# A change to a kernel

A Trainium2 kernel in raw Bass. Each change is traced through the code before it is run; then its result is given, and at the end why.

## The inputs

From the reference program:

~~~python
kernel_name = 'mk_seq_preln_d1_jaxref_r8_72e79f'
~~~

The reference program's inputs, by name, type and shape:

~~~text
L0_attn_x: float32 [2, 1024, 128]
L0_attn_W_attn: float32 [128, 384]
L0_attn_b_attn: float32 [384]
L0_attn_W_proj: float32 [128, 128]
L0_attn_b_proj: float32 [128]
L0_ffn_Wg: float32 [8, 128]
L0_ffn_W1: float32 [8, 512, 128]
L0_ffn_b1: float32 [8, 512]
L0_ffn_Wo: float32 [128, 256]
L0_ffn_bo: float32 [128]
~~~

## The kernel

This version passes the check below. Parts that the changes do not touch are left out, as marked.

~~~python
import concourse.bass as bass
from concourse import mybir
# ... lines 3 to 9 stand in the diff
AX = mybir.AxisListType
P = 128
B, T, C = 2, 1024, 128
H, DH = 16, 8
WIN, POOLED, LEVELS = 64, 8, 4
NB = T // WIN
GH = 4
NG = H // GH
UNITS = B * NG
# ... lines 19 to 30 stand in the diff
C_PADMASK = C_BAND + WIN
C_POOLW = C_PADMASK + NB * LK
C_DEN = C_POOLW + 1
C_IOTA = C_DEN + GH * DH
C_NONPAD = C_IOTA + E
C_ONES = C_NONPAD + NB * LK
C_SEL = C_ONES + P
C_HEAD = C_SEL + 2
C_COLS = C_HEAD + GH
def shape_constants(np):
# ... lines 41 to 47 stand in the diff
    weight = POOLED * 2.0 ** ((np.arange(P) % LK) // POOLED)
    c[:, C_POOLW] = weight
    for j in range(GH):
        c[j * LK:(j + 1) * LK, C_DEN + j * DH:C_DEN + (j + 1) * DH] = weight[:LK, None]
# ... lines 52 to 55 left out
    for r in range(2 * GH):
        c[SR + r, C_HEAD + r % GH] = 1.0
    return c
GENERAL = {"bias", "xT", "qk", "kp", "v", "pv", "guard", "shiftT", "proj", "w1", "w2", "x2T", "gatelog", "hidT", "y"}
ACT_LAST = {"v", "hidT"}
# ... lines 61 to 71 stand in the diff
        if k % 4 == 1 and norms:
# ... lines 73 to 122 stand in the diff
                s.append(("y", t - 1))
    return s + [("hidT", B * TT - 1), ("y", B * TT - 1)]
SCHEDULE = schedule()
# ... lines 126 to 128 left out
SCORE_BANKS = 3
HID_BANKS = 5
P_RING = 4
# ... lines 132 to 137 stand in the diff
        def sb(name, shape, dt=F32):
            return ctx.enter_context(nc.sbuf_tensor(name, shape, dt))
        def sem(name):
# ... lines 141 to 148 stand in the diff
        bv_hi = sb("bv_hi", [2, C], F32R)
        bv_lo = sb("bv_lo", [2, C])
        xres = sb("xres", [P, B * TT, C])
        xnorm = sb("xnorm", [P, B * TT, C])
        attT = sb("attT", [P, T])
        denom = sb("denom", [P, T])
# ... lines 155 to 178 left out
        qst = [sb(f"qst{i}", [P, T], F32R) for i in range(2)]
        qmk = [sb(f"qmk{i}", [P, GH, T], F32R) for i in range(2)]
        kst = [sb(f"kst{i}", [P, PAD + T], F32R) for i in range(2)]
        pks = sb("pks", [SR, NB * LK], F32R)
        pkm = [sb(f"pkm{i}", [P, NB, GH, LK], F32R) for i in range(2)]
        vaug = [sb(f"vaug{i}", [P, NB // 2, GH, WIN]) for i in range(2)]
        work = sb("work", [P, P_RING * 512 + 2 * NB * WIN])
        prob = [work[:, i * 512:(i + 1) * 512].rearrange("p (c j q) -> p c j q", c=2, j=GH) for i in range(P_RING)]
# ... lines 187 to 194 stand in the diff
        rstd = sb("rstd", [P, TT])
        nhalf = sb("nhalf", [P, TT])
        w1_stage = [xpool[:, :, :, :].rearrange("p (t a) l k -> p t (a l k)", t=4), kpool[:, :].rearrange("p (t c) -> p t c", t=4),
                    xnorm[:, 0:4, :], xnorm[:, 4:8, :]]
# ... lines 199 to 207 left out
        x2T = [(xT_hi, xT_lo), (kst[0], kst[1])]
        glog = sb("glog", [P, TT, E])
        gtop = sb("gtop", [P, TT, 8])
        gidx = sb("gidx", [P, TT, 8], U32)
        gidx_f = sb("gidx_f", [P, TT, TOPK])
        gexp = sb("gexp", [P, TT, E])
        gsel = sb("gsel", [P, 2, TT, E])
        gsum = sb("gsum", [P, 4, TT])
        comb = sb("comb", [P, B * TT, E])
        csum = sb("csum", [P, B * TT])
# ... lines 218 to 224 left out
        def gen_bank(step):
            return bank[5 + GEN_AT[step] % GEN_BANKS]
        x_in = [sem(f"x_in{b}") for b in range(3)]
# ... lines 228 to 233 stand in the diff
        wqkv_ready = sem("wqkv_ready")
        gen_full = sem("gen_full")
        gen_hi = sem("gen_hi")
        gen_dve = sem("gen_dve")
        gen_act = sem("gen_act")
        veps_ready, rstd_ready, xn_ready, ln2_ready = sem("veps_ready"), sem("rstd_ready"), sem("xn_ready"), sem("ln2_ready")
        xb_ready = sem("xb_ready")
        pool_ready, shift_ready = sem("pool_ready"), sem("shift_ready")
        qst_in = [sem(f"qst_in{i}") for i in range(2)]
        kst_in = [sem(f"kst_in{i}") for i in range(2)]
        qmk_in = [sem(f"qmk_in{i}") for i in range(2)]
        pkm_in = [sem(f"pkm_in{i}") for i in range(2)]
        shift_in = [sem(f"shift_in{i}") for i in range(2)]
        pks_in = sem("pks_in")
        score_full, exp_done, out_done, norm_done, vaug_ready = (sem(n) for n in ("score_full", "exp_done", "out_done", "norm_done", "vaug_ready"))
        w1_fixed = sem("w1_fixed")
        gl_ready, gsub_ready, gexp_ready, comb_ready = (sem(n) for n in ("gl_ready", "gsub_ready", "gexp_ready", "comb_ready"))
        hid_full, sig_done, hid_done, acc_done = (sem(n) for n in ("hid_full", "sig_done", "hid_done", "acc_done"))
        out_sent = [sem(f"out_sent{i}") for i in range(2)]
        dve_step, pool_step = sem("dve_step"), sem("pool_step")
        def wait_gen_done(eng, step):
            kind = step[0] in ACT_LAST
            n = sum((s[0] in ACT_LAST) == kind for s in GEN[:GEN_AT[step] + 1])
            eng.wait_ge(gen_act if kind else gen_dve, n)
        def wait_gen_full(eng, step):
            eng.wait_ge(gen_full, GEN_AT[step] + 1)
        def wait_gen_hi(eng, step):
            eng.wait_ge(gen_hi, sum(s[0] in ACT_FIRST for s in GEN[:GEN_AT[step] + 1]))
# ... lines 262 to 268 stand in the diff
            xv = x_d.rearrange("b (t p) c -> b p t c", p=P)
            sp.dma_start(xres[:, 0:TT // 2, :], xv[0, :, 0:TT // 2, :]).then_inc(x_in[0], 16)
            sp.dma_start(const[:, :], const_d).then_inc(const_in, 16)
            sp.dma_start(xres[:, TT // 2:TT, :], xv[0, :, TT // 2:TT, :]).then_inc(x_in[1], 16)
            sp.dma_start(xres[:, TT:2 * TT, :], xv[1]).then_inc(x_in[2], 16)
            sp.dma_start(wproj[:, :], wproj_d).then_inc(late_in, 16)
            sp.dma_start(bproj_b[:, :], bproj_d.partition_broadcast(P)).then_inc(late_in, 16)
            sp.dma_start(bo_b[:, :], bo_d.partition_broadcast(P)).then_inc(late_in, 16)
            sp.dma_start(wo_raw[:, :], wo_d).then_inc(late_in, 16)
            sp.dma_start(wg_raw[:, :], wg_d).then_inc(late_in, 16)
            def move(dst, src):
                return sp.dma_start(dst.bitcast(F32), src.bitcast(F32))
            def load_w1(n):
                sp.dma_start(w1_stage[n % STAGES], w1_d[n].rearrange("(t p) c -> p t c", p=P)).then_inc(w1_in[n % STAGES], 16)
            def load_stacks(u):
                b, g, s = u // NG, u % NG, u % 2
                rows = slice(g * GH * DH, (g + 1) * GH * DH)
                wait_gen_done(sp, ("qk", b, 0, 1))
                if u < 2:
                    sp.wait_ge(zero_ready, 1 + u)
                else:
                    sp.wait_ge(score_full, (u - 2) * SPU + 2)
                for n, src in enumerate((q_hi, q_hi, q_lo)):
                    move(qst[s][n * 32:(n + 1) * 32, :], src[rows, :]).then_inc(qst_in[s], 16)
                if u:
                    wait_unit_loads(sp, u - 1, PKM)
                wait_gen_done(sp, ("kp", b))
                for n, src in enumerate((kpool_hi, kpool_lo, kpool_hi)):
                    move(pks[n * 32:(n + 1) * 32, :], src[rows, :]).then_inc(pks_in, 16)
                sp.wait_ge(pks_in, 48 * (u + 1))
                for j in range(GH):
                    move(pkm[s][j:SR:GH, :, j, :], pks[j:SR:GH, :].rearrange("p (c k) -> p c k", k=LK)).then_inc(pkm_in[s], 16)
            def load_local(u):
                g, s = u % NG, u % 2
                rows = slice(g * GH * DH, (g + 1) * GH * DH)
                if u >= 2:
                    sp.wait_ge(score_full, (u - 1) * SPU)
                for n, src in enumerate((k_hi, k_lo, k_hi)):
                    move(kst[s][n * 32:(n + 1) * 32, PAD:], src[rows, :]).then_inc(kst_in[s], 16)
                wait_unit_loads(sp, u, QST)
                for j in range(GH):
                    move(qmk[s][j:SR:GH, j, :], qst[s][j:SR:GH, :]).then_inc(qmk_in[s], 16)
# ... lines 311 to 339 stand in the diff
            for t in range(B * TT):
                wait_gen_done(sp, ("y", t))
                sp.dma_start(out_d[t // TT, (t % TT) * P:(t % TT + 1) * P, :], yout[t % 2][:, :]).then_inc(out_sent[t % 2], 16)
            for i in range(2):
                sp.wait_ge(out_sent[i], 16 * B * TT // 2)
        @block.gpsimd
        def _(gp):
            steps = [0]
            def then(ins):
                steps[0] += 1
# ... lines 350 to 357 stand in the diff
                gp.wait_ge(late_in, 80)
                gp.tensor_tensor(xres[:, b * TT:(b + 1) * TT, :], xres[:, b * TT:(b + 1) * TT, :],
                                 bproj_b[:, :].unsqueeze(1).broadcast_to([P, TT, C]), ALU.add).then_inc(xb_ready, 1)
            def values_of(hu):
                u, h = hu // 2, hu % 2
                b, g = u // NG, u % NG
                if hu == 0 or hu == UNITS:
                    for n in range(2):
                        wait_gen_done(gp, ("v", b, n))
                if hu >= 2:
                    gp.wait_ge(out_done, 4 * (hu - 1))
# ... lines 369 to 373 left out
            def blank_keys(i):
                then(gp.memset(pkm[i][:, :, :, :].bitcast(F32), 0.0))
                then(gp.memset(kst[i][:, 0:PAD].bitcast(F32), 0.0))
                then(gp.memset(kst[i][SR:SR + 2, :].bitcast(F32), 1.0))
                for j in range(GH):
                    then(gp.tensor_copy(pkm[i][SR:SR + 2 * GH, :, j, :],
                                        const[SR:SR + 2 * GH, C_HEAD + j:C_HEAD + j + 1].unsqueeze(2).broadcast_to([2 * GH, NB, LK])))
# ... lines 381 to 390 stand in the diff
                then(gp.memset(vaug[i][:, :, :, :], 0.0))
                for j in range(GH):
                    ins = gp.memset(vaug[i][:, :, j, 32 + j * DH:32 + (j + 1) * DH], 1.0)
# ... lines 394 to 400 left out
            n_ln = 2
            def fix_w1(n):
                st = w1_stage[n % STAGES]
                wait_gen_done(gp, ("bias",))
                gp.wait_ge(w1_in[n % STAGES], 16 * (n // STAGES + 1))
                then(gp.tensor_tensor(st[:, :, 0:C - 1], st[:, :, 0:C - 1], st[:, :, C - 1:C].broadcast_to([P, 4, C - 1]), ALU.subtract))
                gp.tensor_copy(st[:, :, C - 1:C], b1_col[:, 4 * n:4 * n + 4].unsqueeze(2)).then_inc(w1_fixed, 1)
            adds = 0
            for step in SCHEDULE:
                if step[0] == "norm":
# ... lines 411 to 429 stand in the diff
                    then(gp.memset(wg_raw[:, C - 1:C], 0.0))
                    for n in range(STAGES):
                        fix_w1(n)
                elif step[0] == "w1" and step[1] >= STAGES:
                    fix_w1(step[1])
                elif step[0] == "hidden" and step[2] > 0:
                    _, t, e = step
                    gp.wait_ge(hid_done, t * E + e + 1)
                    if e > 1:
                        gp.wait_ge(acc_done, adds)
                    adds += 1
                    gp.tensor_tensor(gacc[t % 2][:, :], gacc[t % 2][:, :], gtmp[(adds - 1) % TMP_RING][:, :], ALU.add).then_inc(acc_done, 1)
        @block.scalar
        def _(act):
# ... lines 444 to 448 left out
            for step in SCHEDULE:
                kind = step[0]
                if kind == "xT":
                    _, b, n = step
# ... lines 453 to 456 left out
                elif kind == "qk":
                    _, b, t, n = step
# ... lines 459 to 464 left out
                    act.activation(arena[:, 2 * t, 512 * n:512 * (n + 1)], gen_bank(step)[:, :], ACT.Identity,
                                   bias=bias_col[:, t:t + 1]).then_inc(gen_hi, 1)
                elif kind == "v":
                    _, b, n = step
# ... lines 469 to 480 left out
                elif kind == "x2T":
                    _, b, n = step
                    wait_gen_full(act, step)
                    act.activation(x2T[b][0][:, PAD + 512 * n:PAD + 512 * (n + 1)], gen_bank(step)[:, :], ACT.Copy).then_inc(gen_hi, 1)
                elif kind == "score":
                    _, u, i = step
                    act.wait_ge(score_full, sc + 1)
                    if i < 2:
                        if u >= 2:
                            act.wait_ge(out_done, 8 * (u - 1))
                        act.activation(probp[u % 2][:, 8 * i:8 * (i + 1), :],
                                       bank[sc % SCORE_BANKS][:, :].rearrange("p (c q) -> p c q", q=WIN), ACT.Exp).then_inc(exp_done, 1)
                    else:
                        if lo >= P_RING:
                            act.wait_ge(out_done, lo - P_RING + 1)
                        act.activation(prob[lo % P_RING][:, :, :, :],
                                       bank[sc % SCORE_BANKS][:, :].rearrange("p (c j q) -> p c j q", c=2, j=GH), ACT.Exp).then_inc(exp_done, 1)
                        lo += 1
                    sc += 1
                elif kind == "norm":
                    _, u, h = step
                    hu, rows, cols = 2 * u + h, slice(32 * (u % NG), 32 * (u % NG + 1)), slice(512 * h, 512 * (h + 1))
                    act.wait_ge(out_done, 4 * (hu + 1))
                    if u == NG and h == 0:
# ... lines 505 to 511 stand in the diff
                    act.wait_ge(hid_full, hn + 1)
                    if hn == 0:
                        act.wait_ge(out_done, 8 * UNITS)
                    if hn >= SIG_RING:
                        act.wait_ge(hid_done, hn - SIG_RING + 1)
                    act.activation(sig[hn % SIG_RING][:, :], bank[hn % HID_BANKS][:, HID:2 * HID], ACT.Sigmoid).then_inc(sig_done, 1)
# ... lines 518 to 526 left out
        def _(dve):
            steps = [0]
            def then(ins):
                steps[0] += 1
# ... lines 531 to 556 stand in the diff
                return ap.rearrange("p (g d j) -> p g d j", g=NG, j=GH)
            def weights():
                dve.memset(xT_hi[:, 0:PAD].bitcast(F32), 0.0)
# ... lines 560 to 563 left out
                dve.tensor_scalar(by_row(wqkv[:, 0:C]), by_d(wattn[:, 0:C]), QSCALE, None, ALU.mult)
                dve.tensor_copy(by_row(wqkv[:, C:2 * C]), by_d(wattn[:, C:2 * C]))
                then(dve.tensor_copy(wqkv[:, 2 * C:3 * C], wattn[:, 2 * C:3 * C]))
                then(dve.tensor_copy(wqkv_hi[:, :], wqkv[:, :]))
# ... lines 568 to 583 stand in the diff
                    bk = gen_bank(step)
                    (wait_gen_hi if kind in ACT_FIRST else wait_gen_full)(dve, step)
                if kind == "bias":
                    dve.tensor_copy(bias_col[:, :], bk[:, 0:2])
                    dve.tensor_copy(b1_col[:, :], bk[:, P:P + 4 * E]).then_inc(gen_dve, 1)
# ... lines 589 to 592 left out
                elif kind == "stat":
                    _, b, n = step
# ... lines 595 to 598 left out
                elif kind == "xT":
                    _, b, n = step
                    if b:
                        dve.wait_ge(pool_ready, b)
                    cols = slice(PAD + 512 * n, PAD + 512 * (n + 1))
# ... lines 604 to 622 left out
                elif kind == "qk":
                    _, b, t, n = step
                    cols = slice(512 * n, 512 * (n + 1))
# ... lines 626 to 635 left out
                elif kind == "pv":
# ... lines 637 to 643 left out
                    for ci in range(4):
                        src = slice(ci * LK, (ci + 1) * LK)
# ... lines 646 to 650 left out
                elif kind == "guard":
                    _, u, m = step
# ... lines 653 to 660 left out
                    dve.tensor_reduce(mx[WIN:P, :, :], sc[WIN:P, :, 1, :, 0, :], AX.X, ALU.max).then_inc(gen_dve, 1)
                elif kind == "shift":
                    u = step[1]
# ... lines 664 to 682 stand in the diff
                    tiles = slice(b * TT + 4 * n, b * TT + 4 * n + 4)
# ... lines 684 to 693 stand in the diff
                    dve.tensor_tensor(w1T_lo[:, step[1], :], bk[:, :], w1T_hi[:, step[1], :].bitcast(F32), ALU.subtract).then_inc(gen_dve, 1)
                elif kind == "w2":
                    dve.tensor_copy(woT[:, :, :], bk[:, 0:HID].rearrange("p (a c) -> p a c", a=2))
                    then(dve.tensor_copy(wgT[:, :], bk[:, HID:HID + E]))
                    then(dve.tensor_copy(wgT_hi[:, :], wgT[:, :]))
                    dve.tensor_tensor(wgT_lo[:, :], wgT[:, :], wgT_hi[:, :].bitcast(F32), ALU.subtract).then_inc(gen_dve, 1)
                elif kind == "x2T":
                    _, b, n = step
                    cols = slice(PAD + 512 * n, PAD + 512 * (n + 1))
                    dve.tensor_tensor(x2T[b][1][:, cols], bk[:, :], x2T[b][0][:, cols].bitcast(F32), ALU.subtract).then_inc(gen_dve, 1)
# ... lines 704 to 733 stand in the diff
                    if e == 0:
                        if t >= 2:
                            wait_gen_full(dve, ("hidT", t - 2))
# ... lines 737 to 742 left out
                    dve.scalar_tensor_tensor(dst[:, :], bank[hn % HID_BANKS][:, 0:HID], comb[:, t, e:e + 1], sig[hn % SIG_RING][:, :],
                                             ALU.mult, ALU.mult).then_inc(hid_done, 1)
# ... lines 745 to 754 left out
        def _(pe):
# ... lines 756 to 761 left out
            for step in SCHEDULE:
                kind = step[0]
                if kind in GENERAL:
                    bk = gen_bank(step)
# ... lines 766 to 773 left out
                elif kind == "xT":
                    _, b, n = step
                    pe.wait_ge(xn_ready, 2 * b + n + 1)
# ... lines 777 to 780 left out
                elif kind == "qk":
                    _, b, t, n = step
                    pe.wait_ge(xt_ready, 2 * b + n + 1)
                    cols = slice(PAD + 512 * n, PAD + 512 * (n + 1))
                    ins = split3(bk[:, :], (wq, wk)[t], (xT_hi[:, cols], xT_lo[:, cols]))
                elif kind == "kp":
                    pe.wait_ge(pool_ready, step[1] + 1)
                    ins = split3(bk[:, :], wk, tuple(x[:, :, :].rearrange("p c k -> p (c k)") for x in (xpool_hi, xpool_lo)))
                elif kind == "v":
                    _, b, n = step
                    pe.wait_ge(cst_ready, 1)
                    pe.wait_ge(xt_ready, 2 * b + n + 1)
                    for i in range(4):
                        t = 4 * n + i
                        rows = slice(PAD + t * P, PAD + (t + 1) * P)
                        out = bk[:, i * C:(i + 1) * C]
                        split3(out, (xT_hi[:, rows], xT_lo[:, rows]), wv, stop=False)
                        ins = pe.matmul(out, rows2[:, NB * LK:NB * LK + P], bv2[:, :], start=False, stop=True)
                elif kind == "pv":
                    b = step[1]
                    for i in range(4):
                        out = bk[:, i * C:(i + 1) * C]
                        split3(out, tuple(x[:, 4 * i:4 * i + 4, :].rearrange("p c k -> p (c k)") for x in (xpool_hi, xpool_lo)), wv, stop=False)
                        ins = pe.matmul(out, rows2[:, 4 * i * LK:4 * (i + 1) * LK], bv2[:, :], start=False, stop=True)
                elif kind == "guard":
                    _, u, m = step
                    wait_unit_loads(pe, u, QST, PKM)
                    for i in range(2):
                        t = 2 * m + i
                        ins = pe.matmul(bk[:, i * 256:(i + 1) * 256], qst[u % 2][0:SR, t * P:(t + 1) * P],
# ... lines 811 to 817 stand in the diff
                    pe.wait_ge(late_in, 80)
                    for i in range(4):
                        t = 4 * n + i
                        ins = pe.matmul(bk[:, i * C:(i + 1) * C], attT[:, t * P:(t + 1) * P], wproj[:, :], start=True, stop=True)
                elif kind == "w1":
                    pe.wait_ge(w1_fixed, step[1] + 1)
                    if step[1] == 0:
                        wait_unit_loads(pe, UNITS - 1, QST, KST)
                        wait_unit_loads(pe, UNITS - 2, QST, KST)
                    for i in range(4):
                        ins = pe.transpose(bk[:, i * P:(i + 1) * P], w1_stage[step[1] % STAGES][:, i, :], ident)
                elif kind == "w2":
                    pe.wait_ge(w1_fixed, STAGES)
# ... lines 831 to 833 left out
                elif kind == "x2T":
                    _, b, n = step
# ... lines 836 to 855 left out
                elif kind == "score":
                    _, u, i = step
                    s = u % 2
                    out = bank[sc % SCORE_BANKS]
                    if sc >= SCORE_BANKS:
                        pe.wait_ge(exp_done, sc - SCORE_BANKS + 1)
                    if i == 0:
                        wait_unit_loads(pe, u, SHIFT)
                    if i < 2:
                        for k in range(8):
                            c = 8 * i + k
                            ins = pe.matmul(out[:, k * WIN:(k + 1) * WIN], pkm[s][0:SR + 2 * GH, c, :, :].rearrange("p j k -> p (j k)"),
                                            qst[s][0:SR + 2 * GH, c * WIN:(c + 1) * WIN], start=True, stop=True)
# ... lines 869 to 886 stand in the diff
                            pe.wait_ge(norm_done, hu - 1)
                    if k == 0 and u % NG == 0:
                        wait_gen_done(pe, ("pv", u // NG))
# ... lines 890 to 897 left out
                elif kind == "hidden":
                    _, t, e = step
# ... lines 900 to 917 left out
def kernel(**inputs):
# ... lines 919 to 923 left out
    for name in _INS:
        a = np.ascontiguousarray(inputs[name])
        arrays[name] = a
        args.append(nc.dram_tensor(name, a.shape, mybir.dt.from_np(a.dtype), kind="ExternalInput").ap())
    arrays["shape_constants"] = shape_constants(np)
    args.append(nc.dram_tensor("shape_constants", (P, C_COLS), F32, kind="ExternalInput").ap())
    args.append(nc.dram_tensor("out", (B, T, C), F32, kind="ExternalOutput").ap())
# ... lines 931 to 933 left out
~~~

## The check

Each version is built for the chip and then run in the instruction-level simulator with its race detector on. The run must end, and the outputs must be finite and agree with the reference within bounds. A version can fail by a data race, a semaphore race, a deadlock, NaN or inf, wrong values, a read of memory that it has not written, or a refusal by the build. The simulator fills memory that was never written with NaN and refuses most reads of bytes that still belong to an earlier tile. The race detector takes semaphore waits and drains, with what follows from them, as order. Queue order serves between TensorE's matmuls and transposes, except in the row-tile case below; on another engine it does not order a compute instruction's write after an earlier compute instruction's read, whatever the distance. It also counts as data races, when nothing orders them, two engines on one PSUM bank and 32-partition quadrant, reads included; two matmuls from different row tiles of one tiling mode into one bank and quadrant; and two Pool instructions in which different Q7 cores both read or both write the same 16 partitions, the cores being counted from each operand's start partition. A wait on an engine's compute instruction covers its earlier compute instructions. Most reads of SBUF or PSUM bytes last written under another tensor's name are refused, padding included.

## Change 1, to the kernel above

~~~diff
--- before.py
+++ after.py
@@ -3,7 +3,6 @@
 from contextlib import ExitStack
 F32 = mybir.dt.float32
 F32R = mybir.dt.float32r
-BF16 = mybir.dt.bfloat16
 U32 = mybir.dt.uint32
 ALU = mybir.AluOpType
 ACT = mybir.ActivationFunctionType
@@ -19,12 +18,12 @@
 LK = LEVELS * POOLED
 TT = T // P
 SLOTS = 3
-SR = SLOTS * GH * DH
+HR = GH * DH
+SR = SLOTS * HR
 E, HID = 8, 256
 TOPK = 2
 LN_EPS, GATE_EPS = 1e-5, 1e-9
 QSCALE = 1.0 / float(DH) ** 0.5
-MASKED = -1.0e30
 PAD = WIN
 C_IDENT = 0
 C_BAND = C_IDENT + P
@@ -41,7 +40,7 @@
     c = np.zeros((P, C_COLS), np.float32)
     c[:, C_IDENT:C_IDENT + P] = np.eye(P)
     key, qry = np.arange(P)[:, None], np.arange(WIN)[None, :]
-    c[:, C_BAND:C_BAND + WIN] = np.where((key > qry) & (key <= qry + WIN), 0.0, MASKED)
+    c[:, C_BAND:C_BAND + WIN] = np.where((key > qry) & (key <= qry + WIN), np.inf, 0.0)
     blk, lev = np.arange(NB)[:, None, None], np.arange(LEVELS)[None, :, None]
     real = np.broadcast_to(blk >= 2 ** lev, (NB, LEVELS, POOLED)).reshape(-1)
     c[:, C_PADMASK:C_PADMASK + NB * LK] = real
@@ -61,11 +60,13 @@
 ACT_FIRST = {"xT", "qk", "w1", "x2T"}
 SPU = 2 + NB // 2
 def schedule():
-    s = [("stat", 0, 0), ("weights",), ("apply", 0, 0), ("stat", 0, 1), ("xT", 0, 0), ("apply", 0, 1), ("bias",), ("xT", 0, 1)]
-    s += [("qk", 0, t, n) for t in range(2) for n in range(2)] + [("pool", 0), ("constants",), ("kp", 0)]
-    s += [("v", 0, 0), ("v", 0, 1), ("pv", 0)]
+    s = [("stat", 0, 0), ("stat", 0, 1), ("weights",), ("apply", 0, 0), ("xT", 0, 0), ("apply", 0, 1), ("bias",), ("xT", 0, 1)]
+    s += [("qk", 0, t, n) for n in range(2) for t in range(2)] + [("pool", 0), ("kp", 0), ("constants",)]
+    s += [("pv", 0), ("v", 0, 0), ("v", 0, 1)]
     s += [("guard", 0, m) for m in range(4)] + [("shift", 0), ("shiftT", 0)]
-    local, norms = [], []
+    unmasked, local, norms = [], [], []
+    def mask():
+        s.append(("mask",) + unmasked.pop(0))
     def attend():
         u, k = local.pop(0)
         s.append(("out", u, k))
@@ -73,50 +74,52 @@
             s.append(norms.pop(0))
         if k % 4 == 3:
             norms.append(("norm", u, k // 4))
+    beside = {
+        0: {0: [("stat", 1, 0)], 1: [("apply", 1, 0)], 2: [("stat", 1, 1)], 3: [("apply", 1, 1)]},
+        NG - 2: {3: [("xT", 1, 0)], 4: [("xT", 1, 1)], 5: [("pool", 1)], 6: [("qk", 1, 0, 0), ("qk", 1, 1, 0)],
+                 7: [("qk", 1, 0, 1), ("qk", 1, 1, 1)], 8: [("kp", 1)]},
+        NG - 1: {7: [("v", 1, 0)], 8: [("v", 1, 1)]},
+        NG: {4: [("div", 0, 0)], 5: [("div", 0, 1), ("proj", 0, 0)], 6: [("proj", 0, 1)], 8: [("stat2", 0, 0)], 9: [("apply2", 0, 0)]},
+        NG + 1: {0: [("stat2", 0, 1)], 3: [("apply2", 0, 1)], 5: [("x2T", 0, 0)], 7: [("x2T", 0, 1)]},
+        NG + 2: {8: [("w2",)], 9: [("gatelog", 0)]},
+        NG + 3: {0: [("gate", 0, 0)], 1: [("gate", 0, 1)], 3: [("gate", 0, 2)], 5: [("gate", 0, 3)]}}
+    for i in range(E):
+        beside[UNITS - 1].setdefault(i + 1, []).append(("w1", i))
     for u in range(UNITS):
-        last_b0, last = u == NG - 1, u == UNITS - 1
         for i in range(SPU):
             s.append(("score", u, i))
+            if unmasked:
+                mask()
             if i >= 2:
                 local.append((u, i - 2))
+                unmasked.append((u, i - 2))
             if len(local) > 2:
                 attend()
-            if u == 0:
-                s += {0: [("stat", 1, 0)], 1: [("apply", 1, 0)], 2: [("stat", 1, 1)], 3: [("apply", 1, 1)]}.get(i, [])
-            if last_b0:
-                s += {0: [("xT", 1, 0), ("xT", 1, 1)], 1: [("qk", 1, 0, 0), ("qk", 1, 0, 1)], 2: [("qk", 1, 1, 0)],
-                      3: [("qk", 1, 1, 1), ("pool", 1)], 4: [("kp", 1)], 8: [("v", 1, 0)], 9: [("v", 1, 1)]}.get(i, [])
-            elif not last:
-                first = 4 if u == 0 else 1
+            s += beside.get(u, {}).get(i, [])
+            if u + 1 < UNITS:
+                first = 4 if u == 0 else 3 if u == NG - 1 else 1
                 if first <= i < first + 4:
                     s.append(("guard", u + 1, i - first))
                 if i == first + 3:
                     s.append(("shift", u + 1))
                 if i == first + 5:
                     s.append(("shiftT", u + 1))
-            if u == NG:
-                s += {5: [("ln2", 0, 0)], 6: [("ln2", 0, 1)], 7: [("x2T", 0, 0)], 8: [("x2T", 0, 1)]}.get(i, [])
-            if u == NG + 1 and i == 8:
-                s.append(("w2",))
-            if u == NG + 2:
-                s += {7: [("gatelog", 0)], 8: [("gate", 0)]}.get(i, [])
-            if last and i >= 1:
-                s += [("w1", i - 1)] if i < E else [("w1", E - 1)] if i == E else []
-        if last_b0 or last:
+        if u % NG == NG - 1:
+            mask()
+            if u == NG - 1:
+                s.append(("pv", 1))
             while local:
                 attend()
             s += norms
             norms.clear()
-            s += [("div", u // NG, 0), ("div", u // NG, 1)]
-        if last_b0:
-            s += [("guard", u + 1, m) for m in range(4)] + [("shift", u + 1), ("pv", 1)]
-            s += [("shiftT", u + 1), ("proj", 0, 0), ("proj", 0, 1)]
-    extra = {(0, 4): [("proj", 1, 0)], (0, 5): [("proj", 1, 1)], (1, 0): [("ln2", 1, 0)], (1, 2): [("ln2", 1, 1)],
-             (1, 5): [("x2T", 1, 0)], (2, 0): [("x2T", 1, 1)], (2, 2): [("gatelog", 1)], (2, 4): [("gate", 1)]}
+    s += [("div", 1, 0), ("div", 1, 1)]
+    beside = {(0, 4): [("proj", 1, 0)], (0, 5): [("proj", 1, 1)], (0, 6): [("stat2", 1, 0)], (1, 0): [("apply2", 1, 0)],
+              (1, 2): [("stat2", 1, 1)], (1, 6): [("apply2", 1, 1)], (2, 1): [("x2T", 1, 0)], (2, 6): [("x2T", 1, 1)],
+              (3, 2): [("gatelog", 1)], (3, 6): [("gate", 1, 0)], (4, 2): [("gate", 1, 1)], (4, 6): [("gate", 1, 2)], (5, 2): [("gate", 1, 3)]}
     for t in range(B * TT):
         for e in range(E):
             s.append(("hidden", t, e))
-            s += extra.get((t, e), [])
+            s += beside.get((t, e), [])
             if t and e == 3:
                 s.append(("hidT", t - 1))
             if t and e == 5:
@@ -132,6 +135,7 @@
 SIG_RING = 3
 TMP_RING = 4
 STAGES = 4
+LN_TILES = TT // 2
 def build(nc, x_d, wattn_d, battn_d, wproj_d, bproj_d, wg_d, w1_d, b1_d, wo_d, bo_d, const_d, out_d):
     ctx = ExitStack()
     with ctx:
@@ -141,8 +145,7 @@
             return ctx.enter_context(nc.semaphore(name))
         const = sb("const", [P, C_COLS])
         ident = const[:, C_IDENT:C_IDENT + P]
-        ident_bf = sb("ident_bf", [P, P], BF16)
-        band_bf = sb("band_bf", [P, WIN], BF16)
+        band = const[:, C_BAND:C_BAND + WIN]
         rows2 = sb("rows2", [2, NB * LK + P], F32R)
         bv2 = sb("bv2", [2, C], F32R)
         bv_raw = sb("bv_raw", [2, C])
@@ -187,8 +190,8 @@
         probp = [work[:, P_RING * 512 + i * T:P_RING * 512 + (i + 1) * T].rearrange("p (c q) -> p c q", q=WIN) for i in range(2)]
         lmax = sb("lmax", [P, TT, GH, LEVELS])
         nshift = sb("nshift", [P, GH, TT])
-        nshift_hi = sb("nshift_hi", [GH * TT, P], F32R)
-        nshift_lo = sb("nshift_lo", [GH * TT, P], F32R)
+        nshift_parts = sb("nshift_parts", [P, 2, GH, TT], F32R)
+        nshiftT = sb("nshiftT", [2 * GH * TT, P], F32R)
         stats = sb("stats", [P, TT, 6])
         mv = sb("mv", [P, TT, 2])
         veps = sb("veps", [P, TT])
@@ -228,6 +231,7 @@
         const_in, wattn_in, late_in = sem("const_in"), sem("wattn_in"), sem("late_in")
         w1_in = [sem(f"w1_in{i}") for i in range(STAGES)]
         cst_ready = sem("cst_ready")
+        mask_done = sem("mask_done")
         xt_ready = sem("xt_ready")
         div_done = sem("div_done")
         zero_ready = sem("zero_ready")
@@ -262,7 +266,7 @@
         def wait_unit_loads(eng, u, *sems):
             for pair, n in sems:
                 eng.wait_ge(pair[u % 2], 16 * n * (u // 2 + 1))
-        QST, KST, QMK, PKM, SHIFT = (qst_in, 3), (kst_in, 3), (qmk_in, 4), (pkm_in, 4), (shift_in, 4)
+        QST, KST, QMK, PKM, SHIFT = (qst_in, 3), (kst_in, 3), (qmk_in, 4), (pkm_in, 4), (shift_in, 2)
         block = ctx.enter_context(nc.Block())
         @block.sync
         def _(sp):
@@ -311,29 +315,36 @@
             def load_shift(u):
                 s = u % 2
                 wait_gen_done(sp, ("shiftT", u))
-                for n, src in enumerate((nshift_hi, nshift_lo)):
-                    move(qmk[s][SR + n:SR + n + 1, :, :].rearrange("p j (i q) -> p (j i) q", q=P), src[:, :])\
-                      .then_inc(shift_in[s], 16)
-                    move(qst[s][SR + n * GH:SR + (n + 1) * GH, :].rearrange("p (i q) -> p i q", q=P), src[:, :])\
-                      .then_inc(shift_in[s], 16)
+                move(qmk[s][SR:SR + 2, :, :], nshiftT[:, :]).then_inc(shift_in[s], 16)
+                move(qst[s][SR:SR + 2 * GH, :], nshiftT[:, :]).then_inc(shift_in[s], 16)
+            load_stacks(0)
+            load_local(0)
             for u in range(UNITS):
-                if u % NG == 0:
-                    load_stacks(u)
-                    load_local(u)
-                if (u + 1) % NG:
-                    if u:
-                        load_stacks(u + 1)
+                if u + 1 == NG:
                     load_shift(u)
-                    if u == 0:
-                        load_stacks(u + 1)
+                    load_stacks(u + 1)
                     load_local(u + 1)
+                elif u == 0:
+                    load_stacks(1)
+                    load_shift(0)
+                    load_local(1)
+                    load_stacks(2)
+                elif u == NG:
+                    load_stacks(u + 1)
+                    load_shift(u)
+                    load_local(u + 1)
+                    load_stacks(u + 2)
                 else:
                     load_shift(u)
-                if u == NG:
-                    wait_gen_full(sp, ("pv", 1))
-                    wait_gen_full(sp, ("x2T", 0, 1))
-                    for i in range(STAGES):
-                        load_w1(i)
+                    if u + 1 < UNITS:
+                        load_local(u + 1)
+                    if u + 2 < UNITS and u + 2 != NG:
+                        load_stacks(u + 2)
+                    if u + 1 == UNITS - 1:
+                        wait_gen_full(sp, ("pv", 1))
+                        wait_gen_full(sp, ("x2T", 0, 1))
+                        for i in range(STAGES):
+                            load_w1(i)
             for n in range(STAGES, E):
                 wait_gen_done(sp, ("w1", n - STAGES))
                 load_w1(n)
@@ -350,8 +361,9 @@
                 ins.then_inc(pool_step, 1)
                 gp.wait_ge(pool_step, steps[0])
             then(gp.memset(nhalf[:, :], -0.5))
-            def rstd_of(n, cols):
-                gp.wait_ge(veps_ready, n)
+            def rstd_of(n):
+                cols = slice(LN_TILES * (n % 2), LN_TILES * (n % 2 + 1))
+                gp.wait_ge(veps_ready, n + 1)
                 gp.tensor_tensor(rstd[:, cols], veps[:, cols], nhalf[:, cols], ALU.pow).then_inc(rstd_ready, 1)
             def add_bproj(b):
                 gp.wait_ge(xn_ready, 2 * (b + 1))
@@ -381,10 +393,10 @@
             def blank_queries(i):
                 gp.memset(qmk[i][:, :, :].bitcast(F32), 0.0).then_inc(zero_ready, 1)
                 gp.wait_ge(zero_ready, i + 1)
+            rstd_of(0)
+            rstd_of(1)
             gp.wait_ge(const_in, 16)
             blank_keys(0)
-            rstd_of(1, slice(0, TT // 2))
-            rstd_of(2, slice(0, TT // 2))
             blank_queries(0)
             then(gp.memset(vwin[0:WIN, 0, :], 0.0))
             for i in range(2):
@@ -411,19 +423,14 @@
                     hu = 2 * step[1] + step[2]
                     if hu + 2 < 2 * UNITS and hu + 2 != UNITS and hu + 2 != UNITS + 1:
                         values_of(hu + 2)
+                elif step[0] in ("stat", "stat2") and step[1:] != (0, 0) and step != ("stat", 0, 1) or step == ("stat2", 0, 0):
+                    rstd_of(n_ln)
+                    n_ln += 1
                 elif step == ("apply", 1, 1):
-                    n_ln += 1
-                    rstd_of(n_ln, slice(0, TT // 2))
                     add_bproj(1)
-                elif step == ("apply", 1, 0):
-                    n_ln += 1
-                    rstd_of(n_ln, slice(0, TT // 2))
                 elif step == ("v", 1, 1):
                     values_of(UNITS)
                     values_of(UNITS + 1)
-                elif step[0] == "ln2":
-                    n_ln += 1
-                    rstd_of(n_ln, slice(0, TT // 2))
                 elif step[0] == "w2":
                     gp.wait_ge(late_in, 80)
                     then(gp.tensor_tensor(wg_raw[:, 0:C - 1], wg_raw[:, 0:C - 1], wg_raw[:, C - 1:C].broadcast_to([E, C - 1]), ALU.subtract))
@@ -505,7 +512,7 @@
                         wait_gen_full(act, ("proj", 0, 1))
                     act.activation(attT[rows, cols], bank[3 + hu % 2][0:32, :], ACT.Copy)
                     act.activation(denom[rows, cols], bank[3 + hu % 2][32:64, :], ACT.Copy).then_inc(norm_done, 1)
-                elif kind == "gate":
+                elif kind == "gate" and step[2] == 0:
                     act.wait_ge(gsub_ready, step[1] + 1)
                     act.activation(gexp[:, :, :], gexp[:, :, :], ACT.Exp).then_inc(gexp_ready, 1)
                 elif kind == "hidden":
@@ -531,26 +538,30 @@
                 ins.then_inc(dve_step, 1)
                 dve.wait_ge(dve_step, steps[0])
             def statistics(tiles):
-                if lns[0]:
-                    dve.wait_ge(xn_ready, min(lns[0], 2 * B))
-                if lns[0] > 2 * B:
-                    dve.wait_ge(ln2_ready, lns[0] - 2 * B)
+                done = lns[0] - 1
+                if done > 0:
+                    dve.wait_ge(xn_ready, min(done, 2 * B))
+                if done > 2 * B:
+                    dve.wait_ge(ln2_ready, done - 2 * B)
+                o = LN_TILES * (lns[0] % 2)
                 for i, t in enumerate(tiles):
-                    ins = dve.bn_stats(stats[:, i, :], xres[:, t, :])
+                    ins = dve.bn_stats(stats[:, o + i, :], xres[:, t, :])
                 then(ins)
-                for i in range(len(tiles)):
-                    ins = dve.bn_aggr(mv[:, i, :], stats[:, i, :])
+                for i in range(LN_TILES):
+                    ins = dve.bn_aggr(mv[:, o + i, :], stats[:, o + i, :])
                 then(ins)
-                dve.tensor_scalar(veps[:, 0:len(tiles)], mv[:, 0:len(tiles), 1], LN_EPS, None, ALU.add).then_inc(veps_ready, 1)
+                dve.tensor_scalar(veps[:, o:o + LN_TILES], mv[:, o:o + LN_TILES, 1], LN_EPS, None, ALU.add).then_inc(veps_ready, 1)
                 lns[0] += 1
             def normalise(tiles):
-                dve.wait_ge(rstd_ready, lns[0])
+                o = LN_TILES * (lns[1] % 2)
+                lns[1] += 1
+                dve.wait_ge(rstd_ready, lns[1])
                 for i, t in enumerate(tiles):
-                    ins = dve.tensor_scalar(xnorm[:, t, :], xres[:, t, :], mv[:, i, 0:1], rstd[:, i:i + 1], ALU.subtract, ALU.mult)
+                    ins = dve.tensor_scalar(xnorm[:, t, :], xres[:, t, :], mv[:, o + i, 0:1], rstd[:, o + i:o + i + 1], ALU.subtract, ALU.mult)
                 return ins
             def tiles_of(b, n):
                 return range(b * TT + 4 * n, b * TT + 4 * n + 4)
-            lns = [0]
+            lns = [0, 0]
             def by_d(ap):
                 return ap.rearrange("p (g j d) -> p g d j", g=NG, j=GH)
             def by_row(ap):
@@ -568,16 +579,44 @@
                 dve.tensor_tensor(wqkv_lo[:, :], wqkv[:, :], wqkv_hi[:, :].bitcast(F32), ALU.subtract).then_inc(wqkv_ready, 1)
             def constants():
                 dve.wait_ge(const_in, 16)
-                dve.tensor_copy(ident_bf[:, :], ident)
-                dve.tensor_copy(band_bf[:, :], const[:, C_BAND:C_BAND + WIN])
                 dve.tensor_copy(rows2[:, :], const[0:2, C_NONPAD:C_NONPAD + NB * LK + P])
                 then(dve.tensor_copy(bv_hi[:, :], bv_raw[:, :]))
                 then(dve.tensor_tensor(bv_lo[:, :], bv_raw[:, :], bv_hi[:, :].bitcast(F32), ALU.subtract))
                 then(dve.tensor_scalar(bv_lo[:, :], bv_lo[:, :], const[0:2, C_SEL + 1:C_SEL + 2], None, ALU.mult))
                 dve.scalar_tensor_tensor(bv2[:, :], bv_hi[:, :].bitcast(F32), const[0:2, C_SEL:C_SEL + 1], bv_lo[:, :], ALU.mult, ALU.add)\
                    .then_inc(cst_ready, 1)
+            def gate(b, part):
+                tiles = slice(b * TT, (b + 1) * TT)
+                if part == 0:
+                    wait_gen_done(dve, ("gatelog", b))
+                    for t in range(TT):
+                        ins = dve.max(gtop[:, t, :], glog[:, t, :])
+                    then(ins)
+                    dve.tensor_tensor(gexp[:, :, :], glog[:, :, :], gtop[:, :, 0:1].broadcast_to([P, TT, E]), ALU.subtract).then_inc(gsub_ready, 1)
+                if part == 1:
+                    for t in range(TT):
+                        ins = dve.max_index(gidx[:, t, :], gtop[:, t, :], glog[:, t, :])
+                    then(ins)
+                    then(dve.tensor_copy(gidx_f[:, :, :], gidx[:, :, 0:TOPK]))
+                    for k in range(TOPK):
+                        ins = dve.tensor_tensor(gsel[:, k, :, :], gidx_f[:, :, k:k + 1].broadcast_to([P, TT, E]),
+                                                const[:, C_IOTA:C_IOTA + E].unsqueeze(1).broadcast_to([P, TT, E]), ALU.is_equal)
+                    then(ins)
+                if part == 2:
+                    dve.wait_ge(gexp_ready, b + 1)
+                    then(dve.tensor_reduce(gsum[:, 0, :], gexp[:, :, :], AX.X, ALU.add))
+                    then(dve.reciprocal(gsum[:, 1, :], gsum[:, 0, :]))
+                    dve.tensor_tensor(gexp[:, :, :], gexp[:, :, :], gsum[:, 1, :].unsqueeze(2).broadcast_to([P, TT, E]), ALU.mult)
+                    then(dve.tensor_tensor(gsel[:, 0, :, :], gsel[:, 0, :, :], gsel[:, 1, :, :], ALU.add))
+                    then(dve.tensor_tensor(gexp[:, :, :], gexp[:, :, :], gsel[:, 0, :, :], ALU.mult))
+                if part == 3:
+                    then(dve.tensor_reduce(gsum[:, 2, :], gexp[:, :, :], AX.X, ALU.add))
+                    then(dve.tensor_scalar(gsum[:, 2, :], gsum[:, 2, :], GATE_EPS, None, ALU.add))
+                    then(dve.reciprocal(gsum[:, 3, :], gsum[:, 2, :]))
+                    then(dve.tensor_tensor(comb[:, tiles, :], gexp[:, :, :], gsum[:, 3, :].unsqueeze(2).broadcast_to([P, TT, E]), ALU.mult))
+                    then(dve.tensor_reduce(csum[:, tiles], comb[:, tiles, :], AX.X, ALU.add))
             then(dve.memset(xpool[:, :, :, :], 0.0))
-            hn = 0
+            hn = lo = 0
             for step in SCHEDULE:
                 kind = step[0]
                 if kind in GENERAL and kind not in ACT_LAST:
@@ -664,19 +703,26 @@
                     wait_gen_done(dve, ("guard", u, 3))
                     if u:
                         wait_gen_full(dve, ("shiftT", u - 1))
-                    dve.tensor_reduce(nshift[:, :, :].rearrange("p j i -> p i j"), lmax[:, :, :, :], AX.X, ALU.min, negate=True)\
+                    then(dve.tensor_reduce(nshift[:, :, :].rearrange("p j i -> p i j"), lmax[:, :, :, :], AX.X, ALU.min, negate=True))
+                    then(dve.tensor_copy(nshift_parts[:, 0, :, :], nshift[:, :, :]))
+                    dve.tensor_tensor(nshift_parts[:, 1, :, :], nshift[:, :, :], nshift_parts[:, 0, :, :].bitcast(F32), ALU.subtract)\
                        .then_inc(shift_ready, 1)
                 elif kind == "shiftT":
                     u = step[1]
                     if u:
                         wait_unit_loads(dve, u - 1, SHIFT)
-                    then(dve.tensor_copy(nshift_hi[:, :], bk[0:GH * TT, 0:P]))
-                    dve.tensor_tensor(nshift_lo[:, :], bk[0:GH * TT, 0:P], nshift_hi[:, :].bitcast(F32), ALU.subtract).then_inc(gen_dve, 1)
+                    dve.tensor_copy(nshiftT[:, :], bk[0:2 * GH * TT, 0:P]).then_inc(gen_dve, 1)
+                elif kind == "mask":
+                    _, u, k = step
+                    dve.wait_ge(exp_done, u * SPU + 2 + k + 1)
+                    dve.tensor_tensor(prob[lo % P_RING][:, :, :, :].rearrange("p c j q -> p (c j) q"),
+                                      prob[lo % P_RING][:, :, :, :].rearrange("p c j q -> p (c j) q"),
+                                      band.unsqueeze(1).broadcast_to([P, 2 * GH, WIN]), ALU.min).then_inc(mask_done, 1)
+                    lo += 1
                 elif kind == "div":
                     _, b, h = step
                     cols = slice(512 * h, 512 * (h + 1))
                     dve.wait_ge(norm_done, 2 * NG * b + 2 * NG - 1 + h)
-                    then(dve.reciprocal(denom[:, cols], denom[:, cols]))
                     dve.tensor_tensor(attT[:, cols], attT[:, cols], denom[:, cols], ALU.mult).then_inc(div_done, 1)
                 elif kind == "proj":
                     _, b, n = step
@@ -684,10 +730,12 @@
                     dve.wait_ge(xb_ready, b + 1)
                     dve.tensor_tensor(xres[:, tiles, :], xres[:, tiles, :], bk[:, :].rearrange("p (t c) -> p t c", t=4), ALU.add)\
                        .then_inc(gen_dve, 1)
-                elif kind == "ln2":
+                elif kind == "stat2":
                     _, b, n = step
                     wait_gen_done(dve, ("proj", b, n))
                     statistics(tiles_of(b, n))
+                elif kind == "apply2":
+                    _, b, n = step
                     then(normalise(tiles_of(b, n)))
                     dve.memset(xnorm[:, b * TT + 4 * n:b * TT + 4 * n + 4, C - 1:C], 1.0).then_inc(ln2_ready, 1)
                 elif kind == "w1":
@@ -704,30 +752,7 @@
                 elif kind == "gatelog":
                     dve.tensor_copy(glog[:, :, :], bk[:, 0:TT * E].rearrange("p (t e) -> p t e", e=E)).then_inc(gen_dve, 1)
                 elif kind == "gate":
-                    b = step[1]
-                    wait_gen_done(dve, ("gatelog", b))
-                    for t in range(TT):
-                        ins = dve.max(gtop[:, t, :], glog[:, t, :])
-                    then(ins)
-                    for t in range(TT):
-                        dve.max_index(gidx[:, t, :], gtop[:, t, :], glog[:, t, :])
-                    dve.tensor_tensor(gexp[:, :, :], glog[:, :, :], gtop[:, :, 0:1].broadcast_to([P, TT, E]), ALU.subtract).then_inc(gsub_ready, 1)
-                    dve.wait_ge(gexp_ready, b + 1)
-                    then(dve.tensor_copy(gidx_f[:, :, :], gidx[:, :, 0:TOPK]))
-                    for k in range(TOPK):
-                        dve.tensor_tensor(gsel[:, k, :, :], gidx_f[:, :, k:k + 1].broadcast_to([P, TT, E]),
-                                                const[:, C_IOTA:C_IOTA + E].unsqueeze(1).broadcast_to([P, TT, E]), ALU.is_equal)
-                    then(dve.tensor_reduce(gsum[:, 0, :], gexp[:, :, :], AX.X, ALU.add))
-                    then(dve.reciprocal(gsum[:, 1, :], gsum[:, 0, :]))
-                    dve.tensor_tensor(gexp[:, :, :], gexp[:, :, :], gsum[:, 1, :].unsqueeze(2).broadcast_to([P, TT, E]), ALU.mult)
-                    then(dve.tensor_tensor(gsel[:, 0, :, :], gsel[:, 0, :, :], gsel[:, 1, :, :], ALU.add))
-                    then(dve.tensor_tensor(gexp[:, :, :], gexp[:, :, :], gsel[:, 0, :, :], ALU.mult))
-                    then(dve.tensor_reduce(gsum[:, 2, :], gexp[:, :, :], AX.X, ALU.add))
-                    then(dve.tensor_scalar(gsum[:, 2, :], gsum[:, 2, :], GATE_EPS, None, ALU.add))
-                    then(dve.reciprocal(gsum[:, 3, :], gsum[:, 2, :]))
-                    then(dve.tensor_tensor(comb[:, b * TT:(b + 1) * TT, :], gexp[:, :, :],
-                                           gsum[:, 3, :].unsqueeze(2).broadcast_to([P, TT, E]), ALU.mult))
-                    then(dve.tensor_reduce(csum[:, b * TT:(b + 1) * TT], comb[:, b * TT:(b + 1) * TT, :], AX.X, ALU.add))
+                    gate(*step[1:])
                 elif kind == "hidden":
                     _, t, e = step
                     dve.wait_ge(sig_done, hn + 1)
@@ -811,7 +836,7 @@
                                         pkm[u % 2][0:SR, 2 * t:2 * t + 2, :, :].rearrange("p c j k -> p (c j k)"), start=True, stop=True)
                 elif kind == "shiftT":
                     pe.wait_ge(shift_ready, step[1] + 1)
-                    ins = pe.transpose(bk[0:GH * TT, 0:P], nshift[:, :, :].rearrange("p j i -> p (j i)"), ident)
+                    ins = pe.transpose(bk[0:2 * GH * TT, 0:P], nshift_parts[:, :, :, :].bitcast(F32).rearrange("p n j i -> p (n j i)"), ident)
                 elif kind == "proj":
                     _, b, n = step
                     pe.wait_ge(div_done, 2 * b + n + 1)
@@ -869,18 +894,17 @@
                     else:
                         if i == 2:
                             wait_unit_loads(pe, u, KST, QMK)
-                        pe.matmul(out[:, :], ident_bf[:, :], band_bf[:, :].unsqueeze(1).broadcast_to([P, 2 * GH, WIN]), start=True, stop=False)
                         for k in range(2):
                             c = 2 * (i - 2) + k
                             ins = pe.matmul(out[:, k * 256:(k + 1) * 256], kst[s][0:SR + 2, c * WIN:c * WIN + P],
-                                            qmk[s][0:SR + 2, :, c * WIN:(c + 1) * WIN], start=False, stop=(k == 1))
+                                            qmk[s][0:SR + 2, :, c * WIN:(c + 1) * WIN], start=True, stop=True)
                     ins.then_inc(score_full, 1)
                     sc += 1
                 elif kind == "out":
                     _, u, k = step
                     hu = 2 * u + k // 4
                     ob = bank[3 + hu % 2]
-                    pe.wait_ge(exp_done, u * SPU + 2 + k + 1)
+                    pe.wait_ge(mask_done, lo + 1)
                     if k % 4 == 0:
                         pe.wait_ge(vaug_ready, hu + 1)
                         if hu >= 2:
~~~

### Trace

1. The hunks in order.
 - Imports and constants: `BF16` and `MASKED` go, and `HR` = 32 leaves `SR` = 96. The band columns become `np.inf` inside and 0.0 outside.
 - `schedule()`: both batch-0 stats come first, `constants` moves after `kp`, and `pv` moves before both `v` steps. `mask` steps appear, and batch-1 and LN2 work is redistributed.
 - Buffers: `ident_bf` and `band_bf` go. `nshift_parts` [128,2,4,8] and `nshiftT` [64,128] arrive, as does semaphore `mask_done`. SHIFT counts 2.
 - SP: the load order changes, with two shift moves per unit.
 - Pool: `rstd_of(n)` works on halves.
 - ACT: Exp runs only for gate part 0.
 - DVE: `statistics` and `normalise` use halves, `gate` has four parts, `mask` is new, `shift` splits hi/lo, and `div` loses its reciprocal.
 - PE: one transpose of 64 columns for the shift, no band matmul, and `out` waits on `mask_done`.

2. LN halves. `lns[0]` = 0 and 1 write halves 0 and 1 with no wait. At 2, `done` = 1 waits `xn_ready` 1, the apply that last read half 0. At 4, `done` = 3 waits `xn_ready` 3. At 6, `done` = 5 waits `xn_ready` 4 and `ln2_ready` 1. Pool's `veps_ready, n + 1` matches: two early calls, then `n_ln` 2 to 7 over two stats and four stat2 steps. Each reuse closes on `dve.wait_ge(xn_ready, min(done, 2 * B))` or its `ln2_ready` companion.

3. The schedule head is now: `xT`, `bias`, `xT`, four `qk`, `pool`, `kp`, `constants`, `pv`, `v`, `v`. Who orders the constants for PE?
 - DVE writes `rows2` and `bv2` only in `constants()`, ending in `.then_inc(cst_ready, 1)`.
 - PE's `v` branch has `pe.wait_ge(cst_ready, 1)`.
 - PE's `pv` branch is printed whole: `b = step[1]`, the loop, `split3(...)`, then `pe.matmul(out, rows2[:, 4 * i * LK:4 * (i + 1) * LK], bv2[:, :], ...)`. It has no wait on `cst_ready`.
 - Before the change, both `v` steps preceded `pv` on PE, so their wait covered it. Now `pv` comes first.

4. Could another wait supply the order? The gen-bank wait is in lines left out, but banks are `5 + GEN_AT % GEN_BANKS` and only 5 to 7 exist, so at most three are in the ring.
 - GEN indices are `kp` = 7 and `pv` = 8. With three banks the reuse wait reaches index 5, a `qk`; with one bank it would reach `kp`.
 - DVE runs `constants` after `kp`, so even the strictest such wait does not cover it.
 - `kp` on PE waits `pool_ready`, and the `pool` step also precedes `constants` on DVE.
 - A `cst_ready` wait hidden in an earlier PE step (`bias`, or inside `split3`, used by `qk`) would have blocked the passing version: there `constants` followed the `qk` evacuations on DVE.
 Nothing orders the `pv` read after the `constants` write.

5. Timing. PE goes from `kp` to `pv` and reaches the first `rows2` read after one `split3`. DVE must first evacuate `kp`, then copy `rows2` and run a chain with three `then` waits before `bv2` is written. The read very likely precedes the first write, so it meets NaN fill and DVE then writes the same bytes unordered. Either way round, the pair PE read / DVE write on `rows2` and `bv2` has no order. The Trainium skill's overview says engines run in parallel and synchronise only through semaphores.

6. Mask ring. ACT writes `prob[lo % 4]`, waiting `out_done` `lo - 3`. DVE waits `exp_done, u * SPU + 2 + k + 1` (3 for the first, 80 for the last) and rewrites in place; PE waits `mask_done, lo + 1`. At u = 0, (0,0) is scored at i = 2, masked at i = 3 and output at i = 4. At the last unit `mask()` flushes the one left before the outs. The `probp` reads are covered through DVE's `exp_done` wait. PE's own `lo` updates are in lines left out.

7. Mask values. `min(p, inf)` keeps p and `min(p, 0)` gives 0, since exp is not negative. Both inputs are SBUF operands starting at partition 0. The local matmuls now use `start=True` on columns 0-255 and 256-511. The PSUM page says `first_mm` clears bits and not data, and no later accumulation touches the first half, so those values stand. Whether an infinite constant itself trips the finite check is not settled by the printed code.

8. Shift. The transpose gives rows ordered (n, j, i), 64 of them. `qmk[SR:SR+2]` takes n as partition and 4096 elements in (j, i, q) order; `qst[SR:SR+8]` takes n*4+j with 1024 elements. Both total 8192, the source's size. Two increments of 16 match SHIFT = 2. Reuse of `nshift_parts` closes on `wait_gen_full(dve, ("shiftT", u - 1))`.

9. SP order with NG = 4: u = 0 gives stacks 1, shift 0, local 1, stacks 2; u = 3 gives shift 3, stacks 4, local 4; u = 6 gives shift 6, local 7, then the w1 loads. Stacks 5 waits `score_full` 32, reached early in unit 3. Local 7 waits 60, the end of unit 5. W1's use of `kpool` follows `sp.wait_ge(pks_in, 48 * 8)` in stacks 7. No cycle appears in the printed waits.

10. Division. ACT's `norm` still copies the raw sum: `act.activation(denom[rows, cols], ..., ACT.Copy)`. `div` now does only `attT * denom` with `ALU.mult`. The removed `dve.reciprocal` has no replacement in any changed line, and left-out lines are unchanged. Attention is thus multiplied by its denominator instead of divided, which is certain to give wrong values if the run reaches comparison.

11. Gate. Part 0 signals `gsub_ready`, ACT's Exp signals `gexp_ready`, and part 2 waits on it. For batch 1, part 3 falls at hidden (5,2), before tile 8 uses `comb`. This closes on `dve.wait_ge(gexp_ready, b + 1)` and the `then` waits, each of which covers the DVE results before it.

12. Ranking. The unordered `rows2`/`bv2` access at `pv` for batch 0 is met first, near the start and on every schedule. The missing reciprocal is also certain, but shows only in final values. The same early read could be reported as unwritten memory or NaN; with the race detector on, the unordered PE read and DVE write is the likeliest report. The forecast is a data race.

Verdict before the run: it fails with a data race (chance of passing: 2 in 100).

### Result

The version produced NaN or inf.

~~~text
NonfiniteError: shape_constants has 4096 nonfinite elements, 2.3005032350826746%
~~~

## Trying a fix

The message counts 4096 nonfinite elements in the input `shape_constants`. In `C_BAND` each of the `WIN` = 64 queries admits 64 keys through `(key > qry) & (key <= qry + WIN)`, and 64 * 64 = 4096. The change's `np.inf` set it off; step 7 left this open. The mask needs only a finite upper bound above every wanted probability, so `3.0e38` serves `ALU.min`, and 0.0 still clears the outside. No other printed constant is infinite. Two faults of the same change stand behind it. As step 3 found, `pv` now runs before the `v` that waited `cst_ready`, so its own PE branch needs that wait. As step 10 found, `div` multiplies by a raw sum, so its reciprocal must return, closed by `then` before the multiply.

~~~diff
--- before.py
+++ after.py
@@ -41,5 +41,5 @@
     c[:, C_IDENT:C_IDENT + P] = np.eye(P)
     key, qry = np.arange(P)[:, None], np.arange(WIN)[None, :]
-    c[:, C_BAND:C_BAND + WIN] = np.where((key > qry) & (key <= qry + WIN), np.inf, 0.0)
+    c[:, C_BAND:C_BAND + WIN] = np.where((key > qry) & (key <= qry + WIN), 3.0e38, 0.0)
     blk, lev = np.arange(NB)[:, None, None], np.arange(LEVELS)[None, :, None]
     real = np.broadcast_to(blk >= 2 ** lev, (NB, LEVELS, POOLED)).reshape(-1)
@@ -724,4 +724,5 @@
                     cols = slice(512 * h, 512 * (h + 1))
                     dve.wait_ge(norm_done, 2 * NG * b + 2 * NG - 1 + h)
+                    then(dve.reciprocal(denom[:, cols], denom[:, cols]))
                     dve.tensor_tensor(attT[:, cols], attT[:, cols], denom[:, cols], ALU.mult).then_inc(div_done, 1)
                 elif kind == "proj":
@@ -824,4 +825,5 @@
                 elif kind == "pv":
                     b = step[1]
+                    pe.wait_ge(cst_ready, 1)
                     for i in range(4):
                         out = bk[:, i * C:(i + 1) * C]
~~~

The bound is finite in fp32, so the input check should pass. The new wait cannot block: DVE reaches `constants` after `kp`, which PE issues before `pv`. The reciprocal restores division. The risk is a fault never yet simulated, most likely in the rewritten SP order: the two shift moves have 2 and 8 destination partitions and may use other DMA engines than the `qmk` reads of `qst` that earlier shift loads may have helped to order. Chance of passing: 62 in 100.

The patched version passed the check.

The run confirms that the three edits together pass; none was tested alone, and the patched version was not run on a chip. The finite bound cures the refusal and keeps the `min` mask. The `pv` edit orders more than it must: `split3` now also waits, although `rows2` and `bv2` are first read by the matmul after it, where the wait could stand instead. The last edit takes back the change's dropped reciprocal.

## Why change 1 failed

What decides comes from the message: in this kernel the nonfinite elements of the input tensor `shape_constants`, which `sp.dma_start(const[:, :], const_d)` reads whole as float32, are refused. The array is made on the host by `shape_constants(np)`, and no engine computed it. Before the change the band held `MASKED` = -1.0e30, which is finite, so the constants were accepted.

For the inf alone, likely only the checker objects, since the mask needs just min(p, inf) = p. The version's other faults would still harm a chip run, which was not made.

The trace in hindsight. Step 7 reached the line and let it go: "Whether an infinite constant itself trips the finite check is not settled by the printed code". Of the constant's value it tested only the arithmetic of the min. A nonfinite input needs no trace of the schedule, and SP's second DMA already reads this one, so step 12 should have ranked it first instead of omitting it. Its claim that the `pv` access is "met first" is false, and so is its forecast that the run reports a data race, which the verdict repeats.

The two faults of steps 3 to 5 and step 10 are real by the code, though no run shows either. The patched version mends both, and no version without the inf was run with them still in place.

To carry over. When a change sets or alters values in an input tensor, such as a mask in a host-built constant tensor, check that every value in it is finite before tracing any schedule; a finite bound above every wanted value serves a min mask as well as inf does.
